# A change to a kernel

A Trainium2 kernel in raw Bass. Each change is traced through the code before it is run; then its result is given, and at the end why.

## The inputs

From the reference program:

~~~python
kernel_name = 'mk_gnn_preln_d1_gnn_r8_573406'
_drawn_inputs = setup_inputs
def setup_inputs(seed: int=0):
    np.random.seed(seed)
    _w = jnp.asarray
    def _rec_inputs():
        import jax
        import jax.numpy as jnp
        _gk = jax.random.key(seed)
        x = -0.000202 + 1 * jax.random.normal(jax.random.fold_in(_gk, 1), (6250, 128), jnp.float32)
        src = jax.random.randint(jax.random.fold_in(_gk, 2), (200000,), 0, 6250, jnp.int32)
        dst = jnp.minimum((6250 * jax.random.uniform(jax.random.fold_in(_gk, 3), (200000,)) ** 2.0).astype(jnp.int32), 49999)
        _o = jnp.argsort(dst, stable=True)
        src = src[_o]
        dst = dst[_o]
        edge_attr_128 = -5.16925e-05 + 1.00005 * jax.random.normal(jax.random.fold_in(_gk, 12), (200000, 128), jnp.float32)
        return (x, src, dst, edge_attr_128)
    x, src, dst, edge_attr_128 = _rec_inputs()
    def _L0_gnn_setup():
        import jax, jax.numpy as jnp
        import numpy as np
        C = 128
        N_NODES = 6250
        N_EDGES = 100000
        BN_EPS = 1e-05
        def batchnorm(h, w, b):
            mu = jnp.mean(h, axis=0)
            var = jnp.mean((h - mu) ** 2, axis=0)
            return (h - mu) * jax.lax.rsqrt(var + BN_EPS) * w + b
        key = jax.random.key(seed)
        ks = jax.random.split(key, 10)
        lim1 = 1.0 / np.sqrt(2 * C)
        lim2 = 1.0 / np.sqrt(2 * C)
        return {'x': jax.random.normal(ks[0], (N_NODES, C), dtype=jnp.float32), 'edge_index': jax.random.randint(ks[1], (2, N_EDGES), 0, N_NODES), 'edge_attr': jax.random.normal(ks[2], (N_EDGES, C), dtype=jnp.float32), 'u': jax.random.normal(ks[3], (256, C), dtype=jnp.float32), 'batch': jax.random.randint(ks[4], (N_NODES,), 0, 256), 'w1': jax.random.uniform(ks[5], (C, 2 * C), jnp.float32, -lim1, lim1), 'b1': jax.random.uniform(ks[6], (C,), jnp.float32, -lim1, lim1), 'bn1_w': jnp.ones((C,), jnp.float32), 'bn1_b': jnp.zeros((C,), jnp.float32), 'w2': jax.random.uniform(ks[7], (C, 2 * C), jnp.float32, -lim2, lim2), 'b2': jax.random.uniform(ks[8], (C,), jnp.float32, -lim2, lim2), 'bn2_w': jnp.ones((C,), jnp.float32), 'bn2_b': jnp.zeros((C,), jnp.float32)}
    _L0_gnn_all = _L0_gnn_setup()
    _L0_gnn_in = {k: v for k, v in _L0_gnn_all.items() if k in ('u', 'w1', 'b1', 'bn1_w', 'bn1_b', 'w2', 'b2', 'bn2_w', 'bn2_b')}
    del _L0_gnn_all
    return {'x': x, 'src': src, 'dst': dst, 'edge_attr_128': edge_attr_128, 'L0_gnn_u': _L0_gnn_in['u'], 'L0_gnn_w1': _L0_gnn_in['w1'], 'L0_gnn_b1': _L0_gnn_in['b1'], 'L0_gnn_bn1_w': _L0_gnn_in['bn1_w'], 'L0_gnn_bn1_b': _L0_gnn_in['bn1_b'], 'L0_gnn_w2': _L0_gnn_in['w2'], 'L0_gnn_b2': _L0_gnn_in['b2'], 'L0_gnn_bn2_w': _L0_gnn_in['bn2_w'], 'L0_gnn_bn2_b': _L0_gnn_in['bn2_b']}
def setup_inputs(seed=0):
    import zlib
    import numpy as np
    out = dict(_drawn_inputs(seed))
    spreads = {'L0_gnn_bn1_w': (1.0, 0.586),
     'L0_gnn_bn1_b': (0.0, 0.8),
     'L0_gnn_bn2_w': (1.0, 0.2),
     'L0_gnn_bn2_b': (0.0, 0.1)}
    factors = {'L0_gnn_b1': 8.0, 'L0_gnn_b2': 8.0}
    for name, (base, spread) in spreads.items():
        noise = np.random.default_rng([zlib.crc32(name.encode()), seed]).standard_normal(out[name].shape)
        drawn = base * np.exp(spread * noise) if base else spread * noise
        out[name] = jnp.asarray(drawn.astype(out[name].dtype))
    for name, factor in factors.items():
        out[name] = (out[name] * factor).astype(out[name].dtype)
    return out
~~~

## The kernel

This version passes the check below. Parts that the changes do not touch are left out, as marked.

~~~python
from contextlib import ExitStack
import concourse.bass as bass
from concourse import mybir
F32 = mybir.dt.float32
BF16 = mybir.dt.bfloat16
I32 = mybir.dt.int32
U32 = mybir.dt.uint32
ALU = mybir.AluOpType
ACT = mybir.ActivationFunctionType
AX_X = mybir.AxisListType.X
ds = bass.ds
P = 128
K = 4
GE = P * K
U = 12
H = 3
CU = U // H
EB = 6
NPS = 3
PU = U // 2
WIN = 48
HALF = 64
BANK = 512
# ... lines 24 to 29 stand in the diff
    eng.wait_ge(sem, value)
def norm(it, s, unroll):
    return it + s // unroll, s % unroll
def exists(it):
    return not (isinstance(it, int) and it < 0)
def gnn_kernel(nc, x, src, dst, edge_attr, w1, b1, bn1_w, bn1_b, w2, b2, bn2_w, bn2_b, out):
    N, C = x.shape
    E = edge_attr.shape[0]
    assert C == P
    NT = -(-N // P)
    NP = NT * P
    N_LAST = N - (NT - 1) * P
    LTURNS = NT // LT
    assert LTURNS * LT == NT
# ... lines 44 to 46 left out
    assert TURNS >= 3 and SHORT == EB and FULL % H == 0
# ... lines 48 to 50 left out
    BLK = -(-GROUPS // P)
# ... lines 52 to 55 left out
    SWIN = BANK
# ... lines 57 to 68 left out
    p_dram = nc.dram_tensor("p_table", [NP, C], F32, kind="Internal").ap()
# ... lines 70 to 72 left out
    base_dram = nc.dram_tensor("base_row_dram", [BLK * P], I32, kind="Internal").ap()
    with ExitStack() as ctx:
        def sb(name, shape, dt=F32):
            return ctx.enter_context(nc.sbuf_tensor(name, shape, dt))
        def sem(name):
            return ctx.enter_context(nc.semaphore(name))
        ps = ctx.enter_context(nc.psum_tensor("ps", [P, 8, BANK], F32))
        ident = sb("ident", [P, P])
        ones_bf = sb("ones_bf", [P, P], BF16)
        minus_half = sb("minus_half", [P, LT])
        minus_one = sb("minus_one", [P, LT])
        ln_eps = sb("ln_eps", [P, LT])
        iota = sb("iota", [P, SWIN])
# ... lines 86 to 93 stand in the diff
        agg_flat = agg[:, :, :].rearrange("p a n -> p (a n)")
        src_idx = sb("src_idx", [P, GROUPS, K], I32)
        rel_dst = sb("rel_dst", [P, GROUPS, K])
        abs_dst = sb("abs_dst", [P, GROUPS, K])
        base_row = sb("base_row", [1, BLK * P], I32)
        flag = sb("flag", [1, 1], I32)
        IB = BLK * GE
        assert 5 * IB <= 2 * TABLE
        raw = [agg_flat[:, i * IB:(i + 1) * IB] for i in range(5)]
        src_raw = raw[0].bitcast(I32).rearrange("p (j e) -> p j e", j=BLK)
        dst_raw = raw[1].bitcast(I32).rearrange("p (j e) -> p j e", j=BLK)
        src_f, dst_f, rel_f = [r.rearrange("p (j e) -> p j e", j=BLK) for r in raw[2:5]]
        dmin = sb("dmin", [P, BLK])
        dmax = sb("dmax", [P, BLK])
        dspan = sb("dspan", [P, BLK])
        dspan1 = sb("dspan1", [P, 1])
        span_all = sb("span_all", [1, 1])
        base_i = sb("base_i", [P, BLK], I32)
        edge_buf = sb("edge_buf", [P, 2 * EB + U + 4, GE])
        e_buf = edge_buf[:, 0:EB, :]
        z_buf = edge_buf[:, EB:2 * EB, :]
        g_buf = edge_buf[:, 2 * EB:2 * EB + U, :]
        t_buf = edge_buf[:, 2 * EB + U:, :]
# ... lines 117 to 119 left out
        idx_now = sb("idx_now", [P, U, K], I32)
        hot_bf = sb("hot_bf", [P, NPS, K, WIN], BF16)
        one_hot = sb("one_hot", [P, NPS, 2, K, HALF])
        win_rows = sb("win_rows", [P, 2, C])
        stats = sb("stats", [P, GROUPS, 6])
        src_space = src_idx[:, :, :].rearrange("p g k -> p (g k)").bitcast(F32)
        cnt_part, inv_part = [src_space[0:PARTS, i * COLS:(i + 1) * COLS] for i in range(2)]
        bn_mv = sb("bn_mv", [P, 2])
        bn_k = sb("bn_k", [P, 5])
        stats2 = sb("stats2", [P, CHF + 1, 6])
        bn2_mv = sb("bn2_mv", [P, 2])
        bn2_k = sb("bn2_k", [P, 5])
# ... lines 132 to 140 stand in the diff
        x_cleared = sem("x_cleared")
        x_first = sem("x_first")
        x_second = sem("x_second")
        x_in = sem("x_in")
        w_in = sem("w_in")
        vec_in = sem("vec_in")
        idx_cleared = sem("idx_cleared")
        src_in = sem("src_in")
        dst_in = sem("dst_in")
        ident_zero = sem("ident_zero")
        consts_ready = sem("consts_ready")
        w_turned = sem("w_turned")
        wT_ready = sem("wT_ready")
        idx_float = sem("idx_float")
        dminmax = sem("dminmax")
        rel_ready = sem("rel_ready")
        base_ready = sem("base_ready")
        base_out = sem("base_out")
        base_in = sem("base_in")
        span_step = sem("span_step")
        span_turned = sem("span_turned")
        flag_ready = sem("flag_ready")
        idx_turned = sem("idx_turned")
        idx_kept = sem("idx_kept")
# ... lines 165 to 176 stand in the diff
        g_in = [sem(f"g_in{s}") for s in range(U)]
        idx_copied = sem("idx_copied")
        e_turned = sem("e_turned")
        eT_ready = sem("eT_ready")
        z_ready = sem("z_ready")
        z_counted = sem("z_counted")
        z_saved = sem("z_saved")
        bn_step = sem("bn_step")
        bn_root = sem("bn_root")
        bn1_ready = sem("bn1_ready")
        cnt_hot = sem("cnt_hot")
        cnt_ready = sem("cnt_ready")
        cnt_added = sem("cnt_added")
# ... lines 190 to 219 left out
        y_ready = sem("y_ready")
        y_kept = sem("y_kept")
        y_counted = sem("y_counted")
        bn2_ready = sem("bn2_ready")
        yexp_ready = sem("yexp_ready")
        ylin_ready = sem("ylin_ready")
        yelu_ready = sem("yelu_ready")
        yelu_turned = sem("yelu_turned")
        res_ready = sem("res_ready")
        res_out = [sem(f"res_out{s}") for s in range(U3)]
        e_full = edge_attr[0:FULL * GE, :].rearrange("(g p k) c -> p g (k c)", p=P, k=K)
        e_tail = edge_attr[FULL * GE:E, :].rearrange("(p k) c -> p (k c)", k=K)
# ... lines 232 to 237 stand in the diff
        iota_row = ps[:, 5, 0:WIN]
        y_bank = [ps[:, b, :] for b in range(U3)]
        turn_bank = [ps[:, U3 + b, :] for b in range(U3)]
        def uses(it, s, depth):
            return it * (U // depth) + s // depth
        def edge_turns(eng, turn):
            turn(0, U)
# ... lines 245 to 254 stand in the diff
            eng.dma_start(raw_idx[0:B_ROWS, BLK - 1, :], ids[b0:FULL * GE].rearrange("(g e) -> g e", e=GE)).then_inc(landed, 16)
            eng.dma_start(raw_idx[B_ROWS:B_ROWS + 1, BLK - 1, 0:TAIL_E],
                          ids[FULL * GE:E].rearrange("(g e) -> g e", g=1)).then_inc(landed, 16)
            eng.dma_start(raw_idx[B_ROWS:B_ROWS + 1, BLK - 1, TAIL_E:GE],
                          ids[FULL * GE:FULL * GE + GE - TAIL_E].rearrange("(g e) -> g e", g=1)).then_inc(landed, 16)
        def node_chunks(eng, step):
            for s in range(U3):
                step(0, s, CH)
            with eng.Fori(1, TURNS3) as it:
                for s in range(U3):
                    step(it, s, CH)
            step(TURNS3, 0, CH_TAIL)
        block = ctx.enter_context(nc.Block())
        @block.sync
        def _(sp):
            def load_x(t0, t1, landed):
# ... lines 271 to 294 stand in the diff
                wait(sp, e_turned, n - EB + H)
                sp.dma_start(e_buf[:, half * H:(half + 1) * H, :], e_full[:, ds(n, H), :]).then_inc(e_in[half], 16)
            def store_z(it, c):
                half = c % 2
                wait(sp, z_saved, count(it, c * H + H))
                sp.dma_start(z_dram[ds(it * CU + c, 1), :, :].rearrange("n p f -> (n p) f"),
                             z_buf[:, half * H:(half + 1) * H, :].rearrange("p a b -> p (a b)")).then_inc(z_out[half], 16)
            def turn_b(it, groups, base_step=False):
                for c in range(groups // H):
                    load_edges(it, c)
                    if base_step and c == 1:
                        sp.wait_ge(base_ready, 1)
# ... lines 307 to 313 left out
            with sp.Fori(1, TURNS) as it:
# ... lines 315 to 318 left out
            sp.dma_start(e_buf[0:TAIL_ROWS, 0, :], e_tail).then_inc(e_in[0], 16)
            for c in range(n_tail - 2, n_tail):
                store_z(TURNS, c)
            sp.wait_ge(z_saved, GROUPS)
            sp.dma_start(z_dram[CHUNKS, :, 0:TAIL_E], z_buf[:, 0, 0:TAIL_E]).then_inc(z_out[0], 16)
# ... lines 324 to 329 left out
            def load_z(it, c):
# ... lines 331 to 333 left out
                wait(sp, lin_ready, (it - 1) * PU + -(-(c * H + H) // 2))
                sp.dma_start(zi_buf[:, c * H:(c + 1) * H, :].rearrange("p a b -> p (a b)"),
                             z_dram[ds(it * CU + c, 1), :, :].rearrange("n p f -> (n p) f")).then_inc(z_in[c], 16)
# ... lines 337 to 342 left out
            def take_inverse(n):
                sp.dma_start(agg[:, 1, ds(n * COLS, COLS)], inv_dram[ds(n * COLS, COLS)].partition_broadcast(P)).then_inc(inv_in, 16)
# ... lines 345 to 359 left out
            with sp.Else():
                all_z_stored()
                sp.wait_ge(z_counted, GROUPS)
                with sp.Fori(0, CHUNKS) as n:
                    for s in range(H):
                        sp.wait_ge(slow_elu, n * H + s + 1)
                        sp.dma_start(e_buf[:, 0, :], z_dram[ds(n, 1), :, s * GE:(s + 1) * GE].rearrange("n p f -> (n p) f")).then_inc(slow_in, 16)
                sp.wait_ge(slow_elu, FULL + 1)
                sp.dma_start(e_buf[:, 0, 0:TAIL_E], z_dram[CHUNKS, :, 0:TAIL_E]).then_inc(slow_in, 16)
# ... lines 369 to 371 left out
                with sp.Fori(0, PARTS) as n:
                    take_inverse(n)
            def store_res(it, s):
                wait(sp, res_ready, it * U3 + s + 1)
                sp.dma_start(out_full[:, ds(it * U3 + s, 1), :, :].rearrange("p n t c -> p (n t) c"),
                             res_buf[:, s, :].rearrange("p (t c) -> p t c", c=C)).then_inc(res_out[s], 16)
            with sp.Fori(0, TURNS3) as it:
# ... lines 379 to 381 left out
            sp.dma_start(out[CHF * CH:N, :], res_buf[0:CH_TAIL, 0, 0:C]).then_inc(res_out[0], 16)
# ... lines 383 to 386 left out
        def _(pool):
            pool.memset(src_raw[:, BLK - 1, :], 0).then_inc(idx_cleared, 1)
            pool.memset(dst_raw[:, BLK - 1, :], 0).then_inc(idx_cleared, 1)
            pool.memset(x_sb[:, NT - 1, :], 0.0).then_inc(x_cleared, 1)
            pool.memset(ident[:, :], 0.0).then_inc(ident_zero, 1)
# ... lines 392 to 397 left out
            pool.affine_select(out=ident[:, :], in_=ident[:, :], compare_op=ALU.not_equal, fill=1.0,
                               base=0, pattern=[[-1, P]], channel_multiplier=1).then_inc(consts_ready, 1)
            pool.wait_ge(consts_ready, 6)
            for i in range(LTURNS):
                tiles = slice(i * LT, (i + 1) * LT)
                pool.wait_ge(ln_step, (i + 1) * LT)
                pool.tensor_tensor(rstd[:, tiles], ln_mv[:, tiles, 1], ln_eps[:, :], ALU.add).then_inc(ln_root, 1)
                pool.wait_ge(ln_root, 3 * i + 1)
                pool.tensor_tensor(rstd[:, tiles], rstd[:, tiles], minus_half[:, :], ALU.pow).then_inc(ln_root, 1)
                pool.wait_ge(ln_root, 3 * i + 2)
                pool.tensor_tensor(ln_bias[:, tiles], ln_mv[:, tiles, 0], rstd[:, tiles], ALU.mult).then_inc(ln_root, 1)
                pool.wait_ge(ln_root, 3 * i + 3)
                pool.tensor_tensor(ln_bias[:, tiles], ln_bias[:, tiles], minus_one[:, :], ALU.mult).then_inc(ln_ready, 1)
            def take_indices(it, c, n):
                for s in range(c * H, c * H + H):
                    wait(pool, g_in[s], 16 * K * it)
                pool.tensor_copy(idx_now[:, c * H:c * H + n, :], src_idx[:, ds(count(it, c * H), n), :]).then_inc(idx_copied, 1)
            def gather(s, rows):
                for k in range(K):
                    pool.indirect_dma_start(
                        out=g_buf[0:rows, s, k * C:(k + 1) * C], out_offset=None,
                        in_=p_dram[:, :],
                        in_offset=bass.IndirectOffsetOnAxis(ap=idx_now[0:rows, s, k:k + 1].bitcast(U32), axis=0),
                    ).then_inc(g_in[s], 16)
            def turn_b(it, groups):
                for c in range(groups // H):
                    pool.wait_ge(idx_copied, it * CU + c + 1)
                    wait(pool, z_ready, count(it - 1, c * H + H))
                    if isinstance(it, int) and it == 0 and c == 1:
                        pool.wait_ge(idx_kept, BLK)
                    if isinstance(it, int) and it == TURNS and c == groups // H - 1:
                        take_indices(TURNS, c + 1, 1)
                    else:
                        take_indices(*norm(it, c + 1, CU), H)
                    for s in range(c * H, c * H + H):
                        gather(s, P)
            pool.wait_ge(idx_kept, 1)
            take_indices(0, 0, H)
            pool.wait_ge(p_out, 16 * LTURNS)
            edge_turns(pool, turn_b)
            pool.wait_ge(idx_copied, CHUNKS + 1)
            pool.wait_ge(z_ready, count(TURNS - 1, SHORT + 1))
            gather(SHORT, TAIL_ROWS)
            pool.wait_ge(bn_step, 1)
            pool.tensor_scalar(bn_k[:, 0:1], bn_mv[:, 1:2], BN_EPS, None, ALU.add).then_inc(bn_root, 1)
            pool.wait_ge(bn_root, 1)
            pool.tensor_tensor(bn_k[:, 0:1], bn_k[:, 0:1], minus_half[:, 0:1], ALU.pow).then_inc(bn_root, 1)
            def line(it, q, groups, cols):
                m = it * PU + q
                for c in sorted({2 * q // H, (2 * q + groups - 1) // H}):
                    pool.wait_ge(z_in[c], 16 * (it + 1))
                wait(pool, lin_turned, m - NPS + 1)
            def line_now(it, q, groups, cols):
                f = q % NPS * 2
                pool.tensor_scalar(f_buf[:, f:f + 2, :].rearrange("p a b -> p (a b)")[:, 0:cols],
                                   zi_buf[:, 2 * q:2 * q + 2, :].rearrange("p a b -> p (a b)")[:, 0:cols],
                                   bn_k[:, 1:2], bn_k[:, 4:5], ALU.mult, ALU.add).then_inc(lin_ready, 1)
# ... lines 455 to 479 left out
            def ratio(it, s, cols):
                n = it * U3 + s
                cs = ds(n * CH, cols)
                wait(pool, mean_ready, n - U3 + 1)
                pool.tensor_tensor(ratio_buf[:, s, 0:cols], agg[:, 0, cs], agg[:, 1, cs], ALU.mult).then_inc(ratio_ready, 1)
            node_chunks(pool, ratio)
            pool.wait_ge(bn_step, 6)
            pool.tensor_scalar(bn2_k[:, 0:1], bn2_mv[:, 1:2], BN_EPS, None, ALU.add).then_inc(bn_root, 1)
# ... lines 488 to 490 left out
        def _(pe):
            pe.wait_ge(consts_ready, 6)
            pe.wait_ge(w_in, 32)
            for i, w in enumerate((w1_sb, w2_sb)):
                for j in range(2):
                    last = pe.transpose(ps[:, 6, (2 * i + j) * C:(2 * i + j + 1) * C], w[:, j * C:(j + 1) * C], ident[:, :])
            last.then_inc(w_turned, 1)
            def turn_indices(what, ready, value, first):
                pe.wait_ge(ready, value)
                for n in range(first, first + BLK):
                    if n >= 2:
                        pe.wait_ge(idx_kept, n - 1)
# ... lines 503 to 530 stand in the diff
                if s % H == 0:
                    pe.wait_ge(e_in[s // H % 2], 16 * (uses(it, s, EB) + 1))
                wait(pe, eT_ready, n - NPS + 1)
                for k in range(K):
                    last = pe.transpose(edge_bank[s % NPS][:, k * rows:(k + 1) * rows],
                                        e_buf[0:rows, s % EB, k * C:(k + 1) * C], ident[0:rows, 0:rows])
                last.then_inc(e_turned, 1)
            def product(it, s, rows):
                n = count(it, s)
                bank = z_bank[s % NPS]
                pe.wait_ge(eT_ready, n + 1)
                wait(pe, z_saved, n - NPS + 1)
                pe.matmul(bank[:, 0:K * rows], wT[:, 1, :], t_buf[:, s % NPS, 0:K * rows], start=True, stop=False)
                pe.wait_ge(g_in[s], 16 * K * (it + 1))
                for k in range(K):
                    last = pe.matmul(bank[:, k * rows:(k + 1) * rows], g_buf[0:rows, s, k * C:(k + 1) * C],
                                     ident[0:rows, 0:rows], start=False, stop=(k == K - 1))
                last.then_inc(z_ready, 1)
            def window_counts(it, s, rows):
                n = count(it, s)
                pe.wait_ge(cnt_hot, n + 1)
                wait(pe, cnt_added, n)
                for k in range(K):
                    last = pe.matmul(win_bank[s % 2][:, 0:WIN], ones_bf[0:rows, :], hot_bf[0:rows, s % NPS, k, :],
                                     start=(k == 0), stop=(k == K - 1))
                last.then_inc(cnt_ready, 1)
# ... lines 557 to 568 left out
            pe.wait_ge(z_saved, GROUPS)
            pe.wait_ge(cnt_added, GROUPS + 1)
            pair_bank = [ps[:, 2 * b:2 * b + 2, :] for b in range(2)]
            def turn_lines(it, q, groups, rows):
                m = it * PU + q
                f = q % NPS * 2
                pe.wait_ge(lin_ready, m + 1)
                wait(pe, elu_ready, m - 2 + 1)
                for g in range(groups):
                    for k in range(K):
                        last = pe.transpose(pair_bank[q % 2][0:rows, g, k * C:(k + 1) * C],
                                            f_buf[:, f + g, k * rows:(k + 1) * rows], ident[:, :])
                last.then_inc(lin_turned, 1)
            def windows(it, q, groups, rows):
# ... lines 583 to 585 left out
                wait(pe, rows_copied, m)
                for k in range(K):
                    for g in range(groups):
                        last = pe.matmul(ps[g * HALF:(g + 1) * HALF, 4, 0:C], one_hot[0:rows, q % NPS, g, k, :],
                                         m_buf[0:rows, q % NPS * 2 + g, k * C:(k + 1) * C],
                                         start=(k == 0), stop=(k == K - 1), tile_position=(0, g * HALF))
                last.then_inc(win_ready, 1)
            def turn_windows(it, q, groups):
# ... lines 594 to 596 left out
                wait(pe, win_added, 2 * (m - 1))
                pe.transpose(ps[:, 6 + q % 2, 0:used], win_rows[0:used, q % 2, :], ident[0:used, 0:used]).then_inc(win_turned, 1)
# ... lines 599 to 619 left out
            with pe.Else():
                def slow_group(n, rows):
                    pe.wait_ge(slow_elu, n + 2)
                    for k in range(K):
                        last = pe.transpose(edge_bank[0][0:rows, k * C:(k + 1) * C],
                                            z_buf[:, 0, k * rows:(k + 1) * rows], ident[:, :])
                    last.then_inc(slow_turned, 1)
                    with pe.Fori(0, NWIN) as w:
# ... lines 628 to 631 left out
                        hot = z_buf[0:rows, 2:2 + K, :]
                        for k in range(K):
                            pe.matmul(win_bank[0][:, :], g_buf[0:rows, 0, k * C:(k + 1) * C], hot[:, k, :],
                                      start=(k == 0), stop=(k == K - 1))
                        for k in range(K):
                            last = pe.matmul(win_bank[1][:, :], ones_bf[0:rows, :], hot[:, k, :].bitcast(BF16)[:, 1:2 * SWIN:2],
                                             start=(k == 0), stop=(k == K - 1))
                        last.then_inc(slow_win, 1)
                with pe.Fori(0, FULL) as n:
                    slow_group(n, P)
                slow_group(FULL, TAIL_ROWS)
            def node_product(it, s, cols):
                n = it * U3 + s
                pe.wait_ge(mean_ready, n + 1)
                wait(pe, y_kept, n - U3 + 1)
                cs = ds(n * CH, cols)
                pe.matmul(y_bank[s][:, 0:cols], wT[:, 2, :], hT[:, cs], start=True, stop=False)
                pe.matmul(y_bank[s][:, 0:cols], wT[:, 3, :], t_buf[:, s, 0:cols], start=False, stop=True).then_inc(y_ready, 1)
            def turn_nodes(it, s, cols):
                n = it * U3 + s
                pe.wait_ge(yelu_ready, n + 1)
                wait(pe, res_ready, n - U3 + 1)
                for t in range(-(-cols // P)):
                    rows = min(P, cols - t * P)
                    last = pe.transpose(turn_bank[s][0:rows, t * C:(t + 1) * C], node_buf[:, s, t * P:t * P + rows], ident[:, :])
                last.then_inc(yelu_turned, 1)
            node_chunks(pe, node_product)
            node_chunks(pe, turn_nodes)
        @block.scalar
# ... lines 661 to 667 stand in the diff
                    act.wait_ge(idx_turned, n + 1)
# ... lines 669 to 690 stand in the diff
            def keep_eT(it, s, rows):
                n = count(it, s)
                act.wait_ge(e_turned, n + 1)
                wait(act, z_ready, n - NPS + 1)
                act.activation(t_buf[:, s % NPS, 0:K * rows], edge_bank[s % NPS][:, 0:K * rows], ACT.Copy).then_inc(eT_ready, 1)
            def keep_z(it, s, rows):
                n = count(it, s)
                act.wait_ge(z_ready, n + 1)
# ... lines 699 to 711 stand in the diff
            keep_z(*TAIL, TAIL_ROWS)
            def exponent(it, q, groups, rows):
                m = it * PU + q
                act.wait_ge(lin_turned, m + 1)
                wait(act, win_ready, m - NPS + 1)
                f = q % NPS * 2
                b = q % 2 * 2
                act.activation(m_buf[0:rows, f:f + groups, :], ps[0:rows, b:b + groups, :], ACT.Exp,
                               bias=minus_one[0:rows, 0:1]).then_inc(exp_ready, 1)
            def copy_rows(it, q, groups):
                m = it * PU + q
                used = groups * HALF
                act.wait_ge(win_ready, m + 1)
                wait(act, win_turned, m - 2 + 1)
                act.activation(win_rows[0:used, q % 2, :], ps[0:used, 4, 0:C], ACT.Copy).then_inc(rows_copied, 1)
# ... lines 727 to 741 left out
            with act.Else():
                def slow_group(n, rows):
                    act.wait_ge(slow_in, 16 * (n + 1))
                    act.activation(t_buf[:, 0, 0:K * rows], e_buf[:, 0, 0:K * rows], ACT.Exp,
                                   bias=bn_k[:, 3:4], scale=bn_k[:, 1:2]).then_inc(slow_exp, 1)
                    act.wait_ge(slow_turned, n + 2)
                    act.wait_ge(slow_win, n * NWIN + 1)
                    act.activation(g_buf[0:rows, 0, :], edge_bank[0][0:rows, :], ACT.Copy).then_inc(slow_edges, 1)
                with act.Fori(0, FULL) as n:
                    slow_group(n, P)
                slow_group(FULL, TAIL_ROWS)
            def keep_y(it, s, cols):
                n = it * U3 + s
                act.wait_ge(y_ready, n + 1)
                act.activation(hT[:, ds(n * CH, cols)], y_bank[s][:, 0:cols], ACT.Identity, bias=vecs[:, 2:3]).then_inc(y_kept, 1)
            def node_exponent(it, s, cols):
                n = it * U3 + s
                wait(act, yelu_turned, n - U3 + 1)
                act.activation(t_buf[:, s, 0:cols], hT[:, ds(n * CH, cols)], ACT.Exp,
                               bias=bn2_k[:, 3:4], scale=bn2_k[:, 1:2]).then_inc(yexp_ready, 1)
                act.activation(node_buf[:, s, 0:cols], hT[:, ds(n * CH, cols)], ACT.Identity,
                               bias=bn2_k[:, 4:5], scale=bn2_k[:, 1:2]).then_inc(ylin_ready, 1)
            node_chunks(act, keep_y)
            act.wait_ge(bn2_ready, 1)
# ... lines 766 to 804 stand in the diff
            dve.tensor_reduce(dmin[:, :], dst_f, AX_X, ALU.min).then_inc(dminmax, 1)
            dve.tensor_reduce(dmax[:, :], dst_f, AX_X, ALU.max).then_inc(dminmax, 1)
            dve.wait_ge(dminmax, 2)
            for j in range(BLK):
                dve.tensor_scalar(rel_f[:, j, :], dst_f[:, j, :], dmin[:, j:j + 1], None, ALU.subtract).then_inc(rel_ready, 1)
            dve.tensor_copy(base_i[:, :], dmin[:, :]).then_inc(base_ready, 1)
            dve.tensor_tensor(dspan[:, :], dmax[:, :], dmin[:, :], ALU.subtract).then_inc(span_step, 1)
            dve.wait_ge(span_step, 1)
            dve.tensor_reduce(dspan1[:, :], dspan[:, :], AX_X, ALU.max).then_inc(span_step, 1)
            dve.wait_ge(span_turned, 1)
            dve.tensor_reduce(span_all[:, :], ps[0:1, 6, 0:P], AX_X, ALU.max).then_inc(span_step, 1)
            dve.wait_ge(span_step, 3)
# ... lines 817 to 822 left out
            def statistics(it, s, rows):
                n = count(it, s)
                dve.wait_ge(z_saved, n + 1)
                dve.bn_stats(stats[:, ds(n, 1), :].rearrange("p n f -> p (n f)"), z_buf[:, s % EB, 0:K * rows]).then_inc(z_counted, 1)
            def hot(matrix, n, groups, rows, columns):
                return dve.tensor_tensor(
                    matrix,
                    rel_dst[0:rows, ds(n, groups), :].rearrange("p n k -> p (n k)").unsqueeze(2).to_broadcast([rows, groups * K, WIN]),
                    columns[0:rows, :].unsqueeze(1).to_broadcast([rows, groups * K, WIN]),
                    ALU.is_equal)
            def count_hot(it, s, rows):
                n = count(it, s)
                wait(dve, cnt_ready, n - NPS + 1)
                hot(hot_bf[0:rows, s % NPS, :, :], n, 1, rows, iota[:, 0:WIN]).then_inc(cnt_hot, 1)
            def add_counts(it, s):
                n = count(it, s)
                base = dve.value_load(base_row[0:1, ds(n, 1)], min_val=0, max_val=N - 1)
                dve.wait_ge(cnt_ready, n + 1)
                dve.wait_ge(cnt_added, n + 1)
                table = agg[:, 1, ds(base, WIN)]
                dve.tensor_tensor(table, table, win_bank[s % 2][:, 0:WIN], ALU.add).then_inc(cnt_added, 1)
# ... lines 844 to 856 left out
            def bn_constants(mv, k, weight, bias, first, root):
                dve.wait_ge(bn_root, root)
                dve.tensor_tensor(k[:, 1:2], k[:, 0:1], weight, ALU.mult).then_inc(bn_step, 1)
                dve.wait_ge(bn_step, first + 1)
                dve.tensor_tensor(k[:, 2:3], mv[:, 0:1], k[:, 1:2], ALU.mult).then_inc(bn_step, 1)
                dve.wait_ge(bn_step, first + 2)
                dve.tensor_tensor(k[:, 3:4], bias, k[:, 2:3], ALU.subtract).then_inc(bn_step, 1)
                dve.wait_ge(bn_step, first + 3)
                dve.tensor_scalar(k[:, 4:5], k[:, 3:4], 1.0, None, ALU.add).then_inc(bn_step, 1)
                dve.wait_ge(bn_step, first + 4)
            dve.wait_ge(z_counted, GROUPS)
            dve.bn_aggr(bn_mv[:, :], stats[:, :, :].rearrange("p n f -> p (n f)")).then_inc(bn_step, 1)
            bn_constants(bn_mv, bn_k, vecs[:, 0:1], vecs[:, 1:2], 1, 2)
            dve.engine_nop().then_inc(bn1_ready, 1)
            def elu(it, q, groups, rows):
                m = it * PU + q
                f = q % NPS * 2
# ... lines 874 to 876 left out
                dve.scalar_tensor_tensor(out=edges, in0=edges, scalar=1.0, in1=ps[0:rows, b:b + groups, :],
                                         op0=ALU.min, op1=ALU.max).then_inc(elu_ready, 1)
            def sum_hot(it, q, groups, rows):
                m = it * PU + q
                wait(dve, win_ready, m - NPS + 1)
                hot(one_hot[0:rows, q % NPS, 0:groups, :, 0:WIN].rearrange("p g k w -> p (g k) w"),
                    count(it, 2 * q), groups, rows, iota_row).then_inc(hot_ready, 1)
            def add_window(it, q, g):
                n = count(it, 2 * q + g)
                base = dve.value_load(base_row[0:1, ds(n, 1)], min_val=0, max_val=N - 1)
                dve.wait_ge(win_turned, it * PU + q + 1)
                wait(dve, win_added, n)
                table = agg[:, 0, ds(base, WIN)]
                dve.tensor_tensor(table, table, ps[:, 6 + q % 2, g * HALF:g * HALF + WIN], ALU.add).then_inc(win_added, 1)
            def invert_counts():
# ... lines 892 to 896 left out
                dve.scalar_tensor_tensor(out=inv_part, in0=cnt_part, scalar=1.0, in1=inv_part, op0=ALU.min, op1=ALU.mult).then_inc(cnt_step, 1)
# ... lines 898 to 923 left out
            with dve.Else():
# ... lines 925 to 929 left out
                def slow_group(n, rows):
                    line = z_buf[:, 0, 0:K * rows]
# ... lines 932 to 934 left out
                    dve.tensor_scalar(line, e_buf[:, 0, 0:K * rows], bn_k[:, 1:2], bn_k[:, 4:5], ALU.mult, ALU.add).then_inc(slow_lin, 1)
# ... lines 936 to 939 left out
                    dve.tensor_copy(now, abs_dst[:, ds(n, 1), :].rearrange("p n k -> p (n k)")).then_inc(slow_dst, 1)
                    with dve.Fori(0, NWIN) as w:
# ... lines 942 to 944 left out
                        for k in range(K):
                            last = dve.tensor_scalar(z_buf[:, 2 + k, :], iota[:, :], now[:, k:k + 1], None, ALU.is_equal)
                        last.then_inc(slow_hot, 1)
# ... lines 948 to 950 left out
                        table = agg[:, :, ds(w * SWIN, SWIN)]
                        dve.tensor_tensor(table, table, ps[:, 6:8, :], ALU.add).then_inc(slow_added, 1)
                        dve.wait_ge(slow_added, step + 2)
                with dve.Fori(0, FULL) as n:
# ... lines 955 to 957 left out
            def mean(it, s, cols):
                n = it * U3 + s
                dve.wait_ge(ratio_ready, n + 1)
                wait(dve, y_ready, n - U3 + 1)
                dve.scalar_tensor_tensor(out=t_buf[:, s, 0:cols], in0=agg[:, 1, ds(n * CH, cols)], scalar=0.0,
                                         in1=ratio_buf[:, s, 0:cols], op0=ALU.is_gt, op1=ALU.subtract).then_inc(mean_ready, 1)
            def node_statistics(it, s, cols):
                n = it * U3 + s
                dve.wait_ge(y_kept, n + 1)
                dve.bn_stats(stats2[:, ds(n, 1), :].rearrange("p n f -> p (n f)"), hT[:, ds(n * CH, cols)]).then_inc(y_counted, 1)
# ... lines 968 to 974 left out
            def residual(it, s, cols):
                n = it * U3 + s
                tiles = -(-cols // P)
                rows = min(P, cols)
                dve.wait_ge(yelu_turned, n + 1)
                wait(dve, res_out[s], 16 * it)
                dve.scalar_tensor_tensor(out=res_buf[0:rows, s, 0:tiles * C], in0=turn_bank[s][0:rows, 0:tiles * C], scalar=-1.0,
                                         in1=x_sb[0:rows, ds(n * (CH // P), tiles), :].rearrange("p t c -> p (t c)"),
                                         op0=ALU.add, op1=ALU.add).then_inc(res_ready, 1)
            LAG = 2
            for first, second in ((mean, node_statistics), (node_elu, residual)):
                def turn_nodes(it, chunks, cols):
                    for s in range(chunks):
                        first(it, s, cols)
# ... lines 989 to 992 left out
                with dve.Fori(1, TURNS3) as it:
# ... lines 994 to 997 left out
                if first is mean:
                    dve.wait_ge(y_counted, CHF + 1)
                    dve.bn_aggr(bn2_mv[:, :], stats2[:, :, :].rearrange("p n f -> p (n f)")).then_inc(bn_step, 1)
                    bn_constants(bn2_mv, bn2_k, vecs[:, 3:4], vecs[:, 4:5], 6, 4)
                    dve.engine_nop().then_inc(bn2_ready, 1)
_INS = ["x", "src", "dst", "edge_attr_128", "L0_gnn_w1", "L0_gnn_b1", "L0_gnn_bn1_w", "L0_gnn_bn1_b",
# ... lines 1004 to 1020 left out
~~~

## The check

Each version is built for the chip and then run in the instruction-level simulator with its race detector on. The run must end, and the outputs must be finite and agree with the reference within bounds. A version can fail by a data race, a semaphore race, a deadlock, NaN or inf, wrong values, a read of memory that it has not written, or a refusal by the build. The simulator fills memory that was never written with NaN and refuses most reads of bytes that still belong to an earlier tile.

## Change 1, to the kernel above

~~~diff
--- before.py
+++ after.py
@@ -24,6 +24,7 @@
 LN_EPS = 1e-5
 BN_EPS = 1e-5
 LT = 7
+ACT_TILES = 3
 def wait(eng, sem, value):
     if isinstance(value, int) and value <= 0:
         return
@@ -86,8 +87,7 @@
         w1_sb = sb("w1_sb", [P, 2 * C])
         w2_sb = sb("w2_sb", [P, 2 * C])
         wT = sb("wT", [P, 4, C])
-        b1_rows = sb("b1_rows", [P, C])
-        vecs = sb("vecs", [P, 5])
+        vecs = sb("vecs", [P, 6])
         x_sb = sb("x_sb", [P, NT, C])
         hT = sb("hT", [P, NP])
         agg = sb("agg", [P, 2, TABLE])
@@ -132,9 +132,8 @@
         ratio_buf = edge_buf[:, 0:U3, :]
         res_buf = edge_buf[:, U3:2 * U3, :]
         node_buf = g_buf[:, 0:U3, :]
-        h_st = e_buf[:, 0:2, :].rearrange("p a b -> p (a b)")[:, 0:LT * P]
-        hT_st = e_buf[:, 2:4, :].rearrange("p a b -> p (a b)")[:, 0:LT * P]
-        p_st = e_buf[:, 4:6, :].rearrange("p a b -> p (a b)")[:, 0:LT * P]
+        x_st = [e_buf[:, b:b + 2, :].rearrange("p a b -> p (a b)")[:, 0:LT * P] for b in (0, 2)]
+        p_st = [z_buf[:, b:b + 2, :].rearrange("p a b -> p (a b)")[:, 0:LT * P] for b in (0, 2)]
         ln_st = g_buf[:, 0, 0:NT * 6].rearrange("p (t f) -> p t f", f=6)
         ln_mv = g_buf[:, 1, 0:NT * 2].rearrange("p (t f) -> p t f", f=2)
         rstd, ln_bias = [g_buf[:, 2, i * NT:(i + 1) * NT] for i in range(2)]
@@ -165,12 +164,12 @@
         ln_step = sem("ln_step")
         ln_root = sem("ln_root")
         ln_ready = sem("ln_ready")
-        h_ready = sem("h_ready")
-        h_turned = sem("h_turned")
-        hT_copied = sem("hT_copied")
-        hT_saved = sem("hT_saved")
+        x_scaled = sem("x_scaled")
+        x_scaled2 = sem("x_scaled2")
+        x_turned = sem("x_turned")
+        hT_kept = sem("hT_kept")
         p_product = sem("p_product")
-        p_added = sem("p_added")
+        p_kept = sem("p_kept")
         p_out = sem("p_out")
         e_in = [sem(f"e_in{h}") for h in range(2)]
         z_out = [sem(f"z_out{h}") for h in range(2)]
@@ -232,6 +231,8 @@
         out_full = out[0:CHF * CH, :].rearrange("(n t p) c -> p n t c", p=P, t=CH // P)
         def count(it, s):
             return it * U + s
+        tr_bank = [ps[:, b:b + 2, :].rearrange("p a b -> p (a b)")[:, 0:LT * P] for b in (0, 4)]
+        p_bank = [ps[:, b:b + 2, :].rearrange("p a b -> p (a b)")[:, 0:LT * P] for b in (2, 6)]
         edge_bank = [ps[:, b, :] for b in range(NPS)]
         z_bank = [ps[:, NPS + b, :] for b in range(NPS)]
         win_bank = [ps[:, 6 + b, :] for b in range(2)]
@@ -245,10 +246,12 @@
             with eng.Fori(1, TURNS) as it:
                 turn(it, U)
             turn(TURNS, SHORT)
-        def node_turns(eng, turn, first=0, last=LTURNS):
-            turn(first)
-            with eng.Fori(first + 1, last) as it:
-                turn(it)
+        def scale_tiles(eng, it, tiles, scale):
+            eng.wait_ge(ln_ready, it + 1)
+            wait(eng, x_turned, it - 1)
+            for t in tiles:
+                tile = it * LT + t
+                scale(x_st[it % 2][:, t * P:(t + 1) * P], x_sb[:, tile, :], rstd[:, tile:tile + 1], ln_bias[:, tile:tile + 1])
         def load_indices(eng, raw_idx, ids, landed):
             b0 = (BLK - 1) * P * GE
             eng.dma_start(raw_idx[:, 0:BLK - 1, :], ids[0:b0].rearrange("(j g e) -> g j e", g=P, e=GE)).then_inc(landed, 16)
@@ -271,24 +274,20 @@
                 sp.dma_start(x_sb[:, t0:t1, :], x[t0 * P:t1 * P, :].rearrange("(t p) c -> p t c", p=P)).then_inc(landed, 16)
             last_x = NT - 1
             load_x(0, LT, x_first)
-            sp.wait_ge(idx_cleared, 1)
-            load_indices(sp, src_raw, src, src_in)
             load_x(LT, 3 * LT, x_second)
             load_x(3 * LT, last_x, x_in)
             sp.wait_ge(x_cleared, 1)
             sp.dma_start(x_sb[0:N_LAST, last_x, :], x[last_x * P:N, :]).then_inc(x_in, 16)
             sp.wait_ge(idx_cleared, 2)
+            load_indices(sp, src_raw, src, src_in)
             load_indices(sp, dst_raw, dst, dst_in)
-            for i, v in enumerate((bn1_w, bn1_b, b2, bn2_w, bn2_b)):
+            for i, v in enumerate((bn1_w, bn1_b, b2, bn2_w, bn2_b, b1)):
                 sp.dma_start(vecs[:, i:i + 1], v.rearrange("(c o) -> c o", o=1)).then_inc(vec_in, 16)
             p_view = p_dram.rearrange("(n t p) c -> p n t c", p=P, t=LT)
-            def turn_a(it):
-                sp.wait_ge(p_added, it + 1)
-                sp.dma_start(p_view[:, ds(it, 1), :, :].rearrange("p n t c -> p (n t) c"),
-                             p_st.rearrange("p (t c) -> p t c", c=C)).then_inc(p_out, 16)
-            node_turns(sp, turn_a)
-            sp.wait_ge(p_out, 16 * LTURNS)
-            sp.wait_ge(hT_saved, LTURNS)
+            for it in range(LTURNS):
+                sp.wait_ge(p_kept, it + 1)
+                sp.dma_start(p_view[:, it, :, :], p_st[it % 2].rearrange("p (t c) -> p t c", c=C)).then_inc(p_out, 16)
+            sp.wait_ge(x_turned, LTURNS)
             def load_edges(it, c):
                 n = count(it, c * H)
                 half = c % 2
@@ -503,28 +502,34 @@
                     for k in range(K):
                         last = pe.transpose(ps[:, 7 - n % 2, k * P:(k + 1) * P], what[:, n - first, k:GE:K], ident[:, :])
                     last.then_inc(idx_turned, 1)
-            tr_bank = ps[:, 0:2, :].rearrange("p a b -> p (a b)")
-            p_bank = ps[:, 2:4, :].rearrange("p a b -> p (a b)")
             pe.wait_ge(wT_ready, 2)
-            def turn_a(it):
-                wait(pe, hT_copied, it)
+            def turn_x(it):
+                pe.wait_ge(x_scaled, (it + 1) * ACT_TILES)
+                pe.wait_ge(x_scaled2, (it + 1) * (LT - ACT_TILES))
+                wait(pe, hT_kept, it - 1)
                 for t in range(LT):
-                    pe.wait_ge(h_ready, it * LT + t + 1)
-                    last = pe.transpose(tr_bank[:, t * P:(t + 1) * P], h_st[:, t * P:(t + 1) * P], ident[:, :])
-                last.then_inc(h_turned, 1)
-                pe.wait_ge(hT_copied, it + 1)
-                wait(pe, p_added, it)
+                    last = pe.transpose(tr_bank[it % 2][:, t * P:(t + 1) * P], x_st[it % 2][:, t * P:(t + 1) * P], ident[:, :])
+                last.then_inc(x_turned, 1)
+            def table(it):
+                pe.wait_ge(hT_kept, it + 1)
+                wait(pe, p_kept, it - 1)
                 for t in range(LT):
-                    last = pe.matmul(p_bank[:, t * P:(t + 1) * P], hT_st[:, t * P:(t + 1) * P], wT[:, 0, :], start=True, stop=True)
+                    tile = it * LT + t
+                    last = pe.matmul(p_bank[it % 2][:, t * P:(t + 1) * P], hT[:, tile * P:(tile + 1) * P], wT[:, 0, :], start=True, stop=True)
                 last.then_inc(p_product, 1)
-            node_turns(pe, turn_a)
+            turn_x(0)
+            for it in range(LTURNS):
+                if it + 1 < LTURNS:
+                    turn_x(it + 1)
+                table(it)
+            pe.wait_ge(p_kept, LTURNS - 1)
             turn_indices(src_f, idx_float, 1, 0)
             turn_indices(rel_f, rel_ready, BLK, BLK)
             turn_indices(dst_f, rel_ready, BLK, 2 * BLK)
             pe.wait_ge(span_step, 2)
             pe.wait_ge(idx_kept, 3 * BLK)
             pe.transpose(ps[0:1, 6, 0:P], dspan1[:, 0:1], ident[:, :]).then_inc(span_turned, 1)
-            pe.wait_ge(p_added, LTURNS)
+            pe.wait_ge(p_kept, LTURNS)
             pe.wait_ge(flag_ready, 1)
             def turn_edges(it, s, rows):
                 n = count(it, s)
@@ -661,7 +666,6 @@
         def _(act):
             act.dma_start(w1_sb[:, :], w1).then_inc(w_in, 16)
             act.dma_start(w2_sb[:, :], w2).then_inc(w_in, 16)
-            act.dma_start(b1_rows[:, :], b1.partition_broadcast(P)).then_inc(vec_in, 16)
             def keep_indices(kept, first):
                 for n in range(first, first + BLK):
                     j = n - first
@@ -669,22 +673,23 @@
                     size = min(P, GROUPS - j * P)
                     act.activation(kept[:, j * P:j * P + size, :].rearrange("p g k -> p k g"),
                                    ps[:, 7 - n % 2, :].rearrange("p (k g) -> p k g", k=K)[:, :, 0:size], ACT.Copy).then_inc(idx_kept, 1)
-            tr_bank = ps[:, 0:2, :].rearrange("p a b -> p (a b)")
-            def rectify(it):
-                act.wait_ge(ln_ready, it + 1)
-                wait(act, h_turned, it)
-                for t in range(LT):
-                    act.activation(h_st[:, t * P:(t + 1) * P], x_sb[:, ds(it * LT + t, 1), :].rearrange("p n c -> p (n c)"),
-                                   ACT.Relu, bias=ln_bias[:, ds(it * LT + t, 1)], scale=rstd[:, ds(it * LT + t, 1)]).then_inc(h_ready, 1)
-            def copy_hT(it):
-                act.wait_ge(h_turned, it + 1)
-                wait(act, p_product, it)
-                wait(act, hT_saved, it)
-                act.activation(hT_st, tr_bank[:, 0:LT * P], ACT.Copy).then_inc(hT_copied, 1)
-            def turn_a(it):
-                rectify(it)
-                copy_hT(it)
-            node_turns(act, turn_a)
+            def scale(out_, x_tile, factor, shift):
+                act.activation(out_, x_tile, ACT.Identity, bias=shift, scale=factor).then_inc(x_scaled, 1)
+            def keep_hT(it):
+                act.wait_ge(x_turned, it + 1)
+                act.activation(hT[:, it * LT * P:(it + 1) * LT * P], tr_bank[it % 2], ACT.Relu).then_inc(hT_kept, 1)
+            def keep_table(it):
+                act.wait_ge(p_product, it + 1)
+                wait(act, p_out, 16 * (it - 1))
+                act.activation(p_st[it % 2], p_bank[it % 2], ACT.Copy).then_inc(p_kept, 1)
+            scale_tiles(act, 0, range(ACT_TILES), scale)
+            for it in range(LTURNS):
+                if it + 1 < LTURNS:
+                    scale_tiles(act, it + 1, range(ACT_TILES), scale)
+                keep_hT(it)
+                if it > 0:
+                    keep_table(it - 1)
+            keep_table(LTURNS - 1)
             keep_indices(src_idx, 0)
             keep_indices(rel_dst, BLK)
             keep_indices(abs_dst, 2 * BLK)
@@ -699,13 +704,15 @@
                 if s % H == 0:
                     wait(act, z_out[s // H % 2], 16 * uses(it, s, EB))
                 wait(act, z_counted, n - EB + 1)
-                act.activation(z_buf[:, s % EB, 0:K * rows], z_bank[s % NPS][:, 0:K * rows], ACT.Copy).then_inc(z_saved, 1)
+                act.activation(z_buf[:, s % EB, 0:K * rows], z_bank[s % NPS][:, 0:K * rows], ACT.Identity,
+                               bias=vecs[:, 5:6]).then_inc(z_saved, 1)
             def turn_b(it, groups):
                 for s in range(groups):
                     keep_eT(it, s, P)
                     before, slot = norm(it, s - 1, U)
                     if exists(before):
                         keep_z(before, slot, P)
+            act.wait_ge(vec_in, 16 * 6)
             edge_turns(act, turn_b)
             keep_eT(*TAIL, TAIL_ROWS)
             keep_z(TURNS, SHORT - 1, P)
@@ -766,39 +773,31 @@
             node_chunks(act, node_exponent)
         @block.vector
         def _(dve):
-            p_bank = ps[:, 2:4, :].rearrange("p a b -> p (a b)")
             def layer_statistics(it):
                 for t in range(it * LT, it * LT + LT):
                     dve.bn_stats(ln_st[:, t, :], x_sb[:, t, :])
                 dve.drain()
                 for t in range(it * LT, it * LT + LT):
                     dve.bn_aggr(ln_mv[:, t, :], ln_st[:, t, :]).then_inc(ln_step, 1)
-            def node_table(it):
-                dve.wait_ge(hT_copied, it + 1)
-                dve.tensor_copy(hT[:, ds(it * LT * P, LT * P)], hT_st).then_inc(hT_saved, 1)
-                dve.wait_ge(p_product, it + 1)
-                wait(dve, p_out, 16 * it)
-                dve.tensor_tensor(p_st.rearrange("p (t c) -> p t c", c=C), p_bank[:, 0:LT * P].rearrange("p (t c) -> p t c", c=C),
-                                  b1_rows[:, :].unsqueeze(1).to_broadcast([P, LT, C]), ALU.add).then_inc(p_added, 1)
+            def scale(out_, x_tile, factor, shift):
+                dve.tensor_scalar(out_, x_tile, factor, shift, ALU.mult, ALU.add).then_inc(x_scaled2, 1)
             dve.wait_ge(x_first, 16)
             layer_statistics(0)
             dve.wait_ge(w_turned, 1)
             dve.tensor_copy(wT[:, 0:3, :].rearrange("p a b -> p (a b)"), ps[:, 6, 0:3 * C]).then_inc(wT_ready, 1)
             dve.tensor_scalar(wT[:, 3, :], ps[:, 6, 3 * C:4 * C], -1.0, None, ALU.mult).then_inc(wT_ready, 1)
-            AHEAD = 3
-            dve.wait_ge(x_second, 16)
-            for it in range(1, AHEAD):
-                layer_statistics(it)
-            dve.wait_ge(x_in, 32)
-            layer_statistics(AHEAD)
-            dve.wait_ge(vec_in, 16 * 6)
             for it in range(LTURNS):
-                node_table(it)
-                if it + 1 + AHEAD < LTURNS:
-                    layer_statistics(it + 1 + AHEAD)
-                if it == AHEAD:
+                if it == 0:
+                    dve.wait_ge(x_second, 16)
+                if it == 2:
+                    dve.wait_ge(x_in, 32)
+                if it + 1 < LTURNS:
+                    layer_statistics(it + 1)
+                scale_tiles(dve, it, range(ACT_TILES, LT), scale)
+                if it == LTURNS - 3:
                     dve.wait_ge(src_in, 64)
                     dve.tensor_copy(src_f, src_raw).then_inc(idx_float, 1)
+            dve.wait_ge(vec_in, 16 * 6)
             dve.wait_ge(dst_in, 64)
             dve.tensor_copy(dst_f, dst_raw).then_inc(idx_float, 1)
             dve.wait_ge(idx_float, 2)
~~~

### Trace

1. The hunks in order.
- `ACT_TILES = 3` is added. `b1_rows` is removed, and `vecs` grows from 5 to 6 columns.
- `h_st`, `hT_st` and `p_st` in `e_buf` become `x_st` (e_buf slots 0-1 and 2-3) and `p_st` (z_buf slots 0-1 and 2-3).
- Five semaphores are replaced by `x_scaled`, `x_scaled2`, `x_turned`, `hT_kept` and `p_kept`. `p_out` stays single.
- `tr_bank` is PSUM banks 0-1 / 4-5, and `p_bank` is banks 2-3 / 6-7. `scale_tiles` replaces `node_turns`.
- SP: index loads move, `b1` goes to `vecs` column 5, the p-table stores form an unrolled loop, and the final wait is `x_turned`.
- PE: `turn_x` runs one turn ahead of `table`.
- ACT: Identity scaling, Relu into `hT`, Copy into `p_st`, and a `b1` bias in `keep_z`.
- DVE: statistics interleave with scaling, and `node_table` is gone.

2. Sizes. NT = 49 and LTURNS = 7, so a turn is 896 fp32. Tiles 0-3 fill the first bank and tiles 4-6 use 384 columns of the second, so no matmul straddles a bank. SBUF shrinks by 512 - 4 bytes per partition.

3. Does the algebra hold? Relu after the transpose equals Relu before it. `z_bank` has channels on partitions, since `wT[:, 1, :]` is stationary, so `bias=vecs[:, 5:6]` adds b1 per channel to every edge once, as the table addition did. Padding rows stay zero. The value is unchanged.

4. `vec_in`: before, five SP loads and one ACT load; now six SP loads. ACT and DVE both wait for 96, the total, before reading `vecs`. No partial count is used.

5. Is `x_st` safe? Turn 2 writes slot 0 after `wait(eng, x_turned, it - 1)`, that is 1, so turn 0 has been transposed. Turn 6 waits for 5, which is turn 4, also slot 0. ACT writes tiles 0-2 and DVE tiles 3-6. PE waits for 3(it+1) and 4(it+1), each counted by one in-order engine. The reads of `x_sb` follow `ln_ready`, which follows the statistics, which follow `x_first`, `x_second` (turns 1, 2) or `x_in` 32 (turn 3 on). Closed.

6. PSUM. `turn_x(2)` rewrites banks 0-1 after `hT_kept` 1. `table(2)` rewrites banks 2-3 after `p_kept` 1, and `table(3)` banks 6-7 after 2. The weight transposes in bank 6 were read before `wT_ready` 2. Index transposes use banks 7 and 6 after `p_kept` 6, when turn 5 has been emptied; turn 6 lies in banks 2-3. The edge phase waits for 7. No bank is met by two engines.

7. Deadlock walk.
- PE: `turn_x(0)`, `turn_x(1)`, `table(0)`, `turn_x(2)`, `table(1)`.
- ACT: scale 0, scale 1, `keep_hT(0)`, scale 2 (`x_turned` 1), `keep_hT(1)`, `keep_table(0)`, then scale 3 (`x_turned` 2), `keep_hT(2)`, `keep_table(1)`.
- `turn_x(2)` needs `hT_kept` 1 and scale 2 from both engines; DVE supplies its part at it = 2 after statistics of turn 3, with `x_in` 32.
- Middle trip: `keep_table(2)` needs `p_product` 3, and `table(2)` needs `hT_kept` 3 and `p_kept` 1, both already given. The last turn ends with `keep_hT(6)`, `keep_table(5)`, `table(6)`, `keep_table(6)`.
- DVE's `src_in` wait at it = 4 depends only on SP loads issued before the store loop. No cycle appears.

8. Handover to the edge phase. SP overwrites e_buf after `x_turned` 7, when PE has read all of `x_st`. ACT's first `keep_z` writes z_buf slot 0 after `z_ready`, which needs `g_in`, whose gathers follow `pool.wait_ge(p_out, 16 * LTURNS)`. 112 is the full total, so every read of `p_st` has ended, and `rstd` and `ln_bias` in g_buf are dead by then.

9. Reuse of `p_st` inside the loop. The lines are `wait(act, p_out, 16 * (it - 1))` on ACT and, on SP, `sp.wait_ge(p_kept, it + 1)` followed by a store with `.then_inc(p_out, 16)`.
- Turn 0: ACT fills p_st[0], `p_kept` = 1, SP issues store 0.
- Turn 1: the target is 0, so ACT does not stop; it fills p_st[1], `p_kept` = 2, SP issues store 1. SP never waits for store 0.
- Turn 2: ACT waits for `p_out` >= 16 and then overwrites p_st[0].

10. Does 16 prove that store 0 has finished? Up to 16 increments of store 1 can be pending on the same semaphore beside those of store 0. The Trainium skill's DMA page says that the increments come from up to 16 engines finishing independently, that completion is not FIFO per issuing engine, and that with two DMAs in flight on one semaphore such a threshold can pass before the earlier one has landed, so each in-flight slot needs its own. Eight counts from store 0 and eight from store 1 meet 16.

11. Could something else order store 0 before store 1? PE's `table` waits on `p_kept` and `hT_kept`, never on `p_out`. The old code waited `p_out` at 16 * it before writing the single `p_st`, so at most one store was outstanding; that wait went with `node_table`. The other two-slot DMA streams printed here split their semaphore: `e_in[half]`, `z_out[half]`; so does the four-slot `res_out[s]`. Nothing closes the question.

12. The same pattern repeats at turns 3 to 6: target 32 at turn 3 with stores 1 and 2 possibly outstanding, target 80 at turn 6 with stores 4 and 5. The companion effect is an ACT write to p_st[0] while store 0 still reads it, a data race that stems from the same wait.

13. Ranking. Values, shapes, banks and progress all hold. The one fault is the `p_out` wait, which increments of either store can meet. It is first met at `keep_table(2)`, and as a property of the wait it should be reported as a semaphore race ahead of the overwritten buffer. What remains uncertain is whether the detector treats stores of one queue as ordered. The forecast is a semaphore race.

Verdict before the run: it fails with a semaphore race (chance of passing: 17 in 100).

### Result

The version failed with a semaphore race.

~~~text
SemaphoreRace: Activation (I-3285) waits for semaphore $133 p_out >= 16, which can be met by SP (I-73) (incremented it to 16) and also by SP (I-75) (incremented it to 32): on hardware the wait may pass after either.
~~~

## Trying a fix

Steps 9 to 11 found this. Activation (I-3285) is `keep_table(2)` waiting for p_out >= 16; SP (I-73) and SP (I-75) are stores 0 and 1. A repair needs one semaphore per `p_st` slot, with per-slot counts; Pool's total wait must cover both.

~~~diff
--- before.py
+++ after.py
@@ -171,5 +171,5 @@
         p_product = sem("p_product")
         p_kept = sem("p_kept")
-        p_out = sem("p_out")
+        p_out = [sem(f"p_out{b}") for b in range(2)]
         e_in = [sem(f"e_in{h}") for h in range(2)]
         z_out = [sem(f"z_out{h}") for h in range(2)]
@@ -287,5 +287,5 @@
             for it in range(LTURNS):
                 sp.wait_ge(p_kept, it + 1)
-                sp.dma_start(p_view[:, it, :, :], p_st[it % 2].rearrange("p (t c) -> p t c", c=C)).then_inc(p_out, 16)
+                sp.dma_start(p_view[:, it, :, :], p_st[it % 2].rearrange("p (t c) -> p t c", c=C)).then_inc(p_out[it % 2], 16)
             sp.wait_ge(x_turned, LTURNS)
             def load_edges(it, c):
@@ -433,5 +433,6 @@
             pool.wait_ge(idx_kept, 1)
             take_indices(0, 0, H)
-            pool.wait_ge(p_out, 16 * LTURNS)
+            pool.wait_ge(p_out[0], 16 * ((LTURNS + 1) // 2))
+            pool.wait_ge(p_out[1], 16 * (LTURNS // 2))
             edge_turns(pool, turn_b)
             pool.wait_ge(idx_copied, CHUNKS + 1)
@@ -681,5 +682,5 @@
             def keep_table(it):
                 act.wait_ge(p_product, it + 1)
-                wait(act, p_out, 16 * (it - 1))
+                wait(act, p_out[it % 2], 16 * (it // 2))
                 act.activation(p_st[it % 2], p_bank[it % 2], ACT.Copy).then_inc(p_kept, 1)
             scale_tiles(act, 0, range(ACT_TILES), scale)
~~~

Turn 2 waits for 16 on slot 0, which only store 0 can supply, because store 2 follows `p_kept` 3. Later turns repeat this per slot. Pool waits for 64 and 48, the totals of four and three stores, before any gather. One more semaphore is used. The remaining risks are a left-out use of `p_out` and a second fault hidden by the first; the printed handovers show neither, so a pass is likely. Chance of passing: 90 in 100.

The patched version passed the check.

The run confirms that the per-slot counts remove the reported race and that no further fault shows; the patched version was not run on a chip. The patch cures the fault and gives up nothing of the two-slot overlap. No other printed place needs mending. The cause's "A repair needs one semaphore per `p_st` slot" is too strict: one `p_out` with a target of `16 * it` would also close it, at the cost of that overlap.

## Why change 1 failed

The Trainium skill's DMA page gives the rule: up to 16 engines finish a DMA independently, so a shared semaphore can reach a threshold before the earlier DMA has landed. A chip could therefore write wrong rows into the p table (not run). Before the change DVE waited for `16 * it`, the full total issued, before it refilled the single `p_st`.

The trace in hindsight. The forecast was right. Steps 9 and 10 decided it, and both hold. Step 11 correctly found what had protected the old code. The targets 32 at turn 3 and 80 at turn 6 in step 12 recount correctly, as do `p_kept` 6 in step 6 and 112 in step 8. Step 13 left open whether the detector treats stores of one queue as ordered. The message settles it: it counts either store's increment as able to meet the wait. The patched version passed, which agrees with the steps that found no other fault.

To carry over. When a DMA staging buffer goes from one slot to two, check that each wait to refill a slot counts either only that slot's own transfers or every transfer issued so far on its semaphore; on a shared semaphore, a threshold below the total already issued does not prove that the earlier transfer has finished when nothing else orders the later one after it.
